# A change to a kernel

A Trainium2 kernel in raw Bass. Each change is traced through the code before it is run; then its result is given, and at the end why.

## The inputs

From the reference program:

~~~python
kernel_name = 'mk_gnn_resnorm_d2_gnn_r32_95b544'
~~~

The reference program's inputs, by name, type and shape:

~~~text
x: float32 [50000, 64]
src: int32 [100000]
dst: int32 [100000]
L0_gnn_gamma: float32 [64]
L0_gnn_beta: float32 [64]
L0_gnn_W1: float32 [128, 128]
L0_gnn_b1: float32 [128]
L0_gnn_W2: float32 [128, 64]
L0_gnn_b2: float32 [64]
L1_gnn_U: float32 [64, 64]
L1_gnn_V: float32 [64, 64]
~~~

## The kernel

This version passes the check below. Parts that the changes do not touch are left out, as marked.

~~~python
import concourse.bass as bass
from concourse import mybir
from contextlib import ExitStack
F32 = mybir.dt.float32
BF16 = mybir.dt.bfloat16
I32 = mybir.dt.int32
ALU = mybir.AluOpType
ACT = mybir.ActivationFunctionType
AX = mybir.AxisListType
N = 50000
E = 100000
C = 64
HID = 128
P = 128
EPS = 1e-5
S = 4
GE = S * P
U = 4
G = U * -(-E // (U * GE))
T = G * S
EP = G * GE
IDX_COLS = T + U * S
MW = P // 2 + 1
D = 4
DM = D * P
K = -(-(N // 2) // DM)
MP = K * DM
NP = 2 * MP
NEED = -(-(E - N + N - (K - 1) * 2 * DM + 2 * MW) // P)
NEED_STEP = 2 * DM // P
BODY_NODES = U * GE // (2 * DM)
NODES_FROM = -(-(NEED + S) // (U * S))
BODIES = G // U
NODES_HEAD = 3
Q_IN = BODY_NODES * (BODIES - NODES_FROM)
# ... lines 36 to 47 stand in the diff
    return not isinstance(g, int) or g >= 2
def gnn_kernel(nc, x, src_cols, dst_cols, dst_prev_cols, dst_next_cols, dst_rows, dst_prev_rows, dst_low,
               gamma, beta, W1, b1, W2, b2, U_t, V_t, out):
    y_dram = nc.dram_tensor("y_dram", [MP, 2 * C], F32, kind="Internal").ap()
    mask_dram = nc.dram_tensor("mask_dram", [2, EP], BF16, kind="Internal").ap()
    ctx = ExitStack()
    with ctx:
        def sb(name, shape, dt=F32):
            return ctx.enter_context(nc.sbuf_tensor(name, shape, dt))
        def sem(name):
            return ctx.enter_context(nc.semaphore(name))
        agg = sb("agg", [P, MP])
        ident = sb("ident", [P, P])
        ones = sb("ones", [P, P])
# ... lines 62 to 74 left out
        wh = sb("wh", [P, HID])
        w2 = sb("w2", [HID, C])
        b1c = sb("b1c", [P, 1])
        b1f = sb("b1f", [P, 1])
        b2c = sb("b2c", [P, 1])
        gam = sb("gam", [P, 1])
# ... lines 81 to 86 stand in the diff
        zero = sb("zero", [P, 1])
        idx = [sb(f"idx{h}", [P, 2 * S], I32) for h in range(2)]
        xx = [sb(f"xx{u}", [P, S, 2 * C]) for u in range(U)]
        xsxd = [sb(f"xsxd{u}", [P, GE]) for u in range(U)]
        masks = [sb(f"masks{u}", [P, GE], BF16) for u in range(U)]
        hid = [sb(f"hid{i}", [P, GE]) for i in range(2)]
        runmax = [sb(f"runmax{i}", [P, GE]) for i in range(2)]
        mrow = sb("mrow", [P, S, C])
        onehot = [sb(f"onehot{i}", [P, S, 2 * MW]) for i in range(2)]
# ... lines 96 to 102 stand in the diff
        std = sb("std", [P, 2, 2 * D])
        rstd = sb("rstd", [P, 2 * D])
        bank = [ctx.enter_context(nc.psum_tensor(f"bank{i}", [P, 512], F32)) for i in range(8)]
        ps_xt, ps_h, ps_m = bank[0], bank[1], bank[2]
        ps_bt = bank[3][:, :].rearrange("p (s c) -> p s c", s=S)
        ps_sel = bank[4][:, 0:S * MW].rearrange("p (s m) -> p s m", s=S)
# ... lines 109 to 115 stand in the diff
        s_edges = sem("edge_tables_loaded")
        s_weights = sem("weights_loaded")
        s_pool = sem("pool_constants")
        s_const = sem("dve_constants")
# ... lines 120 to 129 stand in the diff
        s_std = sem("std_ready")
        s_bias = sem("bias_product")
        s_wready = sem("layer0_weights_ready")
# ... lines 133 to 139 stand in the diff
        s_xs = sem("xs_copied")
        s_xd = sem("xd_scanned")
        s_h = sem("hidden_product")
        s_relu = sem("hidden_ready")
        s_m = sem("message_product")
        s_ms = sem("max_scanned")
        s_bt = sem("max_transposed")
        s_btc = sem("max_rows_copied")
        s_hot = sem("onehot_ready")
        s_sel = sem("windows_ready")
        s_add = sem("windows_added")
# ... lines 151 to 155 left out
        class NodeSems:
            def __init__(self, tag):
                self.loaded = [sem(f"{tag}_rows_loaded{i}") for i in range(2)]
                self.t = sem(f"{tag}_rows_transposed")
# ... lines 160 to 165 stand in the diff
                self.std = sem(f"{tag}_std")
                self.rstd = sem(f"{tag}_rstd")
                self.res = sem(f"{tag}_normed")
                self.clear = sem(f"{tag}_agg_cleared")
                self.stored = [sem(f"{tag}_stored{i}") for i in range(2)]
        class Step:
            def __init__(self, h, j):
                self.h, self.j = h, j
            def group(self, back):
                return self.h * 2 + (self.j - back)
            def slot(self, back):
                return (self.j - back) % 2
            def turns(self, back):
                return self.h + (self.j - back) // 2
        def node_steps_after(lag):
            return [Step(q // 2, q % 2) for q in range(Q_IN, K + 3 + lag)]
        n0, n1 = NodeSems("n0"), NodeSems("n1")
        x_flat = x.rearrange("(m r) c -> m (r c)", r=2)
        x_nodes = x_flat.rearrange("(k p j) c -> k p (j c)", p=P, j=D)
        y_nodes = y_dram.rearrange("(k p j) c -> k p (j c)", p=P, j=D)
        out_nodes = out.rearrange("(m r) c -> m (r c)", r=2).rearrange("(k p j) c -> k p (j c)", p=P, j=D)
# ... lines 187 to 194 stand in the diff
            for h in range(2):
                sp.dma_start(idx[h][:, :], src_cols[:, 2 * S * h:2 * S * (h + 1)]).then_inc(s_idx[h], 16)
# ... lines 197 to 211 stand in the diff
                sp.dma_start(idx[h][:, :],
                             src_cols[:, bass.ds(it * (U * S) + (U * S + 2 * S * h), 2 * S)]).then_inc(loaded[h], 16)
            def body0(it, reuse):
                for h in range(2):
                    for u in (2 * h, 2 * h + 1):
                        load_masks(it * U + u, u, reuse)
                    load_idx(it, h, s_gather, s_idx)
            def node_step(q, ns, src, dst, lag):
                if live(q.group(-1)):
                    if reused(q.group(-1)):
                        sp.wait_ge(ns.t, q.group(0))
                    node_load(q.group(-1), q.slot(-1), ns, src)
                if live(q.group(lag + 3)):
                    sp.wait_ge(ns.res, q.group(lag + 2))
                    sp.dma_start(dst[bass.ds(q.group(lag + 3) * -1 + (K - 1), 1), :, :].rearrange("k p c -> (k p) c"),
                                 res[q.slot(lag + 3)][:, :]).then_inc(ns.stored[q.slot(lag + 3)], 16)
            def node_load(g, i, ns, src):
                sp.dma_start(xt[i][:, :], src[bass.ds(g * -1 + (K - 1), 1), :, :].rearrange("k p c -> (k p) c")
                             ).then_inc(ns.loaded[i], 16)
            def all_stored(ns):
                for i in range(2):
                    sp.wait_ge(ns.stored[i], 16 * ((K + 1 - i) // 2))
            def nodes0(h, j):
                node_step(Step(h, j), n0, x_nodes, y_nodes, 0)
# ... lines 236 to 256 left out
            for h in range(2):
                sp.dma_start(idx[h][:, :], src_cols[:, 2 * S * h:2 * S * (h + 1)]).then_inc(s_idx1[h], 16)
# ... lines 259 to 270 left out
            for q in node_steps_after(1):
                node_step(q, n1, y_nodes, out_nodes, 1)
            all_stored(n1)
            for h in range(2):
                sp.wait_ge(s_idx[h], 16 * (BODIES + 1))
                sp.wait_ge(s_idx1[h], 16 * (BODIES + 1))
        @block.gpsimd
        def _(pool):
            pool.memset(ident[:, :], 0.0).then_inc(s_pool, 1)
            pool.memset(ones[:, :], 1.0).then_inc(s_pool, 1)
            pool.memset(zero[:, :], 0.0).then_inc(s_pool, 1)
# ... lines 282 to 285 left out
            pool.affine_select(out=ident[:, :], in_=ident[:, :], compare_op=ALU.not_equal, fill=1.0,
                               base=0, pattern=[[-1, P]], channel_multiplier=1).then_inc(s_pool, 1)
            def gather_group(it, u, table, loaded, gathered):
                h = u // 2
                if u % 2 == 0:
                    pool.wait_ge(loaded[h], it * 16 + 16)
                pool.sem_inc(s_clear, 1)
                for s in range(S):
                    col = (u % 2) * S + s
                    pool.indirect_dma_start(out=xx[u][:, s, 0:C], out_offset=None, in_=table,
                                            in_offset=bass.IndirectOffsetOnAxis(ap=idx[h][:, col:col + 1], axis=0),
# ... lines 297 to 302 stand in the diff
                    gather_group(it, u, x, s_idx, s_gather)
            for i in range(2):
                pool.wait_ge(n0.stored[i], 16 * ((K + 1 - i) // 2))
            for u in range(U):
                gather_group(0, u, y_rows, s_idx1, s_gather1)
            with pool.Fori(1, G // U) as it:
# ... lines 309 to 312 left out
        def _(act):
            for dst, s_ in ((dcol, dst_cols), (dprev, dst_prev_cols), (dnext, dst_next_cols)):
                act.dma_start(dst[:, :], s_).then_inc(s_edges, 16)
            act.dma_start(mb[:, :], dst_low.to_broadcast([P, T])).then_inc(s_edges, 16)
# ... lines 317 to 321 left out
            act.dma_start(w2[:, :], W2).then_inc(s_weights, 16)
            act.dma_start(b1c[:, :], b1).then_inc(s_weights, 16)
            for lo in (0, C):
                act.dma_start(b2c[lo:lo + C, :], b2).then_inc(s_weights, 16)
                act.dma_start(gam[lo:lo + C, :], gamma).then_inc(s_weights, 16)
                act.dma_start(bet[lo:lo + C, :], beta).then_inc(s_weights, 16)
            act.wait_ge(s_pool, 7)
            for lo in (0, C):
                act.dma_start(bdu[lo:lo + C, lo:lo + C], U_t).then_inc(s_wu, 16)
                act.dma_start(bdv[lo:lo + C, lo:lo + C], V_t).then_inc(s_wu, 16)
            act.wait_ge(s_tab, 3)
            act.dma_start(mask_dram[0:1, :].rearrange("a (p n) -> (a p) n", p=P), carry_row[:, :]
# ... lines 334 to 428 stand in the diff
                for j in range(2):
                    nodes1(it - NODES_FROM, j)
            with act.Fori(NODES_FROM + NODES_HEAD, BODIES) as it:
                for j in range(2):
                    nodes1(it - NODES_FROM, j)
            for q in node_steps_after(1):
                node_step(q, n1, 1)
        @block.vector
        def _(dve):
            dve.memset(epsc[:, :], EPS).then_inc(s_const, 1)
            for t in runmax:
                dve.memset(t[C:P, :], 0.0).then_inc(s_const, 1)
            dve.wait_ge(s_pool, 7)
            dve.tensor_copy(iota_p, iota_i[:, :]).then_inc(s_const, 1)
            dve.memset(cmat[:, :], 0.0).then_inc(s_const, 1)
            dve.wait_ge(s_const, 5)
            for lo in (0, C):
                dve.memset(cmat[lo:lo + C, lo:lo + C], -1.0 / C).then_inc(s_const, 1)
            dve.wait_ge(s_const, 7)
            dve.tensor_tensor(cmat[:, :], cmat[:, :], ident[:, :], ALU.add).then_inc(s_const, 1)
# ... lines 449 to 452 left out
            dve.tensor_scalar(reset_row[:, :], carry_row[:, :], 1.0, BIG, ALU.subtract, ALU.mult
# ... lines 454 to 460 left out
            dve.wait_ge(s_tab, 5)
            dve.tensor_tensor(rel[:, :], dcol[:, :], mb2[:, :], ALU.subtract).then_inc(s_tab, 1)
            dve.tensor_tensor(rel_end[:, :], dcol[:, :], dnext[:, :], ALU.is_equal).then_inc(s_tab, 1)
            dve.wait_ge(s_tab, 8)
# ... lines 465 to 511 stand in the diff
                    skip_runtime_bounds_check_because="half of a node's number, from a table clamped at zero")
                return starts
            def add_windows(g, ps, ready, added):
                starts = window_starts(g)
                dve.wait_ge(ready, g + 1)
                for s in range(S):
                    w = agg[:, bass.ds(starts[s], MW)]
                    if s:
                        dve.wait_ge(added, g * S + s)
                    dve.tensor_tensor(w, w, ps[:, s, :], ALU.add).then_inc(added, 1)
            def build_onehot(g, i, table, ready):
                dve.tensor_tensor(onehot[i][:, :, :],
# ... lines 524 to 573 stand in the diff
                                      rstd[:, :].unsqueeze(2).to_broadcast([P, 2 * D, C]), ALU.mult
                                      ).then_inc(ns.res, 1)
# ... lines 576 to 610 stand in the diff
                    if reuse:
                        dve.wait_ge(s_sel1, g - 1)
                    build_onehot(g, u % 2, rel, s_hot1)
                if add:
                    if not first_add:
                        dve.wait_ge(s_add1, (g - 1) * S)
                    add_windows(g - 1, ps_win[(u - 1) % 2], s_sel1, s_add1)
            def body1(it, nodes):
                for u in range(U):
                    step1(it * U + u, u, True, True, True)
                    if u % 2:
                        nodes(it - NODES_FROM, u // 2)
            for g in range(U):
                step1(g, g, True, g >= 1, g >= 2, g == 1)
            with dve.Fori(1, NODES_FROM) as it:
                body1(it, no_nodes)
            for it in range(NODES_FROM, NODES_FROM + NODES_HEAD):
                body1(it, nodes1)
            with dve.Fori(NODES_FROM + NODES_HEAD, BODIES) as it:
# ... lines 630 to 697 stand in the diff
                    for r in range(2):
                        last = pe.matmul(ps[r * C:(r + 1) * C, s, :], rows(s), hot[:, s, r * MW:(r + 1) * MW],
                                         start=True, stop=True)
# ... lines 701 to 724 stand in the diff
                              start=False, stop=True).then_inc(ns.uv, 1)
# ... lines 726 to 733 stand in the diff
            def nodes0(h, j):
                node_step(Step(h, j), n0, 0)
            def nodes1(h, j):
                node_step(Step(h, j), n1, 1)
            def no_nodes(h, j):
# ... lines 739 to 757 stand in the diff
                pe.wait_ge(s_gather1[u], it * (S * 16) + S * 16)
                pe.wait_ge(s_hot1, g + 1)
                if reuse:
                    pe.wait_ge(s_add1, (g - 1) * S)
                windows(lambda s: xx[u][:, s, 0:C], onehot[u % 2], ps_win[u % 2], s_sel1)
            def body1(it, nodes):
                for u in range(U):
                    step1(it * U + u, u, it, True)
                    if u % 2 == 0:
                        nodes(it - NODES_FROM, u // 2)
            for g in range(U):
                step1(g, g, 0, g >= 2)
            with pe.Fori(1, NODES_FROM) as it:
                body1(it, no_nodes)
            pe.wait_ge(s_wu, 64)
            for it in range(NODES_FROM, NODES_FROM + NODES_HEAD):
                body1(it, nodes1)
            with pe.Fori(NODES_FROM + NODES_HEAD, BODIES) as it:
                body1(it, nodes1)
            for q in node_steps_after(1):
                node_step(q, n1, 1)
def kernel(x, src, dst, L0_gnn_gamma, L0_gnn_beta, L0_gnn_W1, L0_gnn_b1, L0_gnn_W2, L0_gnn_b2, L1_gnn_U, L1_gnn_V):
# ... lines 780 to 818 left out
~~~

## The check

Each version is built for the chip and then run in the instruction-level simulator with its race detector on. The run must end, and the outputs must be finite and agree with the reference within bounds. A version can fail by a data race, a semaphore race, a deadlock, NaN or inf, wrong values, a read of memory that it has not written, or a refusal by the build. The simulator fills memory that was never written with NaN and refuses most reads of bytes that still belong to an earlier tile. The race detector takes semaphore waits and drains, with what follows from them, as order. Queue order serves between TensorE's matmuls and transposes, except in the row-tile case below; on another engine it does not order a compute instruction's write after an earlier compute instruction's read, whatever the distance. It also counts as data races, when nothing orders them, two engines on one PSUM bank and 32-partition quadrant, reads included; two matmuls from different row tiles of one tiling mode into one bank and quadrant; and two Pool instructions in which different Q7 cores both read or both write the same 16 partitions, the cores being counted from each operand's start partition. A wait on an engine's compute instruction covers its earlier compute instructions. Most reads of SBUF or PSUM bytes last written under another tensor's name are refused, padding included.

## Change 1, to the kernel above

~~~diff
--- before.py
+++ after.py
@@ -36,12 +36,14 @@
 assert BODY_NODES == 2 and NEED + NEED_STEP * (K - 1) <= T
 XR = N // P
 XT = N - XR * P
-XC = 5
+XC = 3
 XRC = XR // XC
-XB = 6
-XN = XRC // XB
-assert XC * XRC == XR and XB * XN == XRC
+XH = XRC // 2
+SG = 2 * XC
+assert XC * XRC == XR and 2 * XH == XRC and XRC <= 512
 BIG = 3.0e38
+def past(n):
+    return not isinstance(n, int) or n > 0
 def live(g):
     return not isinstance(g, int) or 0 <= g < K
 def reused(g):
@@ -81,6 +83,9 @@
         bet = sb("bet", [P, 1])
         bdu = sb("bdu", [P, P])
         bdv = sb("bdv", [P, P])
+        x_tail = sb("x_tail", [XT, C])
+        bn = sb("bn", [P, C, XC, 6])
+        dev = sb("dev", [P, C * SG])
         statrow = sb("statrow", [P, 2, 2, C])
         cols = sb("cols", [P, 8])
         epsc = sb("epsc", [P, 1])
@@ -96,7 +101,8 @@
         cmat = sb("cmat", [P, P])
         xt = [sb(f"xt{i}", [P, DM]) for i in range(2)]
         in_t = [sb(f"in_t{i}", [P, DM]) for i in range(2)]
-        act_t = [sb(f"act_t{i}", [P, DM]) for i in range(2)]
+        act_t = sb("act_t", [P, DM])
+        res_t = sb("res_t", [P, DM])
         sq = sb("sq", [P, DM])
         res = [sb(f"res{i}", [P, DM]) for i in range(2)]
         ssq = sb("ssq", [P, 2, 2 * D])
@@ -109,7 +115,7 @@
         iota_p = bank[4][:, 320:320 + 2 * MW]
         ps_in = bank[5]
         ps_cen = bank[6:8]
-        ps_sum, ps_ssq, ps_mean, ps_cols = bank[0], bank[1], bank[2][:, 0:C], bank[3]
+        ps_sum, ps_ssq, ps_cols = bank[0], bank[1], bank[3]
         ps_win = [b[:, 0:S * MW].rearrange("p (s m) -> p s m", s=S) for b in bank[0:2]]
         ps_uv = bank[2]
         s_xl = [sem(f"x_loaded{c}") for c in range(XC + 1)]
@@ -120,10 +126,9 @@
         s_wu = sem("weights_uv_loaded")
         s_tab = sem("tables_step")
         s_maskrows = sem("mask_rows_stored")
-        s_sum = sem("x_summed")
-        s_mean = sem("mean_ready")
-        s_cen = sem("x_centred")
-        s_sq = sem("x_squared")
+        s_bn = sem("load_statistics")
+        s_sum = sem("means_summed")
+        s_dev = sem("deviations")
         s_ssq = sem("squares_summed")
         s_st = sem("statistics_step")
         s_colp = sem("statistics_columns")
@@ -133,7 +138,8 @@
         s_aggz = sem("agg_zeroed")
         s_idx = [sem(f"idx_loaded{h}") for h in range(2)]
         s_gather = [sem(f"gathered{u}") for u in range(U)]
-        s_mask = [sem(f"masks_loaded{u}") for u in range(U)]
+        s_carry = [sem(f"carry_masks_loaded{u}") for u in range(U)]
+        s_reset = [sem(f"reset_masks_loaded{u}") for u in range(U)]
         s_clear = sem("gather_slots_clear")
         s_pre = sem("loop_rows_marked")
         s_t = sem("x_transposed")
@@ -160,6 +166,7 @@
                 self.copy = sem(f"{tag}_rows_copied")
                 self.uv = sem(f"{tag}_uv_product")
                 self.act = sem(f"{tag}_relu")
+                self.sum = sem(f"{tag}_residual")
                 self.cen = sem(f"{tag}_centred")
                 self.sq = sem(f"{tag}_squared")
                 self.ssq = sem(f"{tag}_squares_summed")
@@ -187,8 +194,12 @@
         y_rows = y_dram.rearrange("m (r c) -> (m r) c", r=2)
         x_stat = x[0:XR * P, :].rearrange("(p n) c -> p (n c)", p=P)
         xs_view = agg[:, 0:XR * C]
-        x_tail = agg[0:XT, XR * C:XR * C + C]
-        last0, last1 = G + 3, G + 1
+        def bn_field(n):
+            return bn[:, :, :, :].rearrange("p c l (e q) -> p (c l e) q", e=2)[:, :, n]
+        DEPTH = 5
+        HEAD = 2
+        def stages(g):
+            return [q for q in range(DEPTH + 1) if 0 <= g - q < G]
         block = ctx.enter_context(nc.Block())
         @block.sync
         def _(sp):
@@ -197,15 +208,15 @@
             for c in range(XC):
                 sp.dma_start(xs_view[:, c * XRC * C:(c + 1) * XRC * C],
                              x_stat[:, c * XRC * C:(c + 1) * XRC * C]).then_inc(s_xl[c], 16)
-            sp.dma_start(x_tail, x[XR * P:N, :]).then_inc(s_xl[XC], 16)
+            sp.dma_start(x_tail[:, :], x[XR * P:N, :]).then_inc(s_xl[XC], 16)
             sp.wait_ge(s_maskrows, 32)
             def load_masks(g, u, reuse):
-                if reuse:
-                    sp.wait_ge(s_ms, g - U + 1)
-                for row, lo in ((1, 0), (0, C)):
+                for row, lo, loaded, scanned in ((0, C, s_carry, s_xd), (1, 0, s_reset, s_ms)):
+                    if reuse:
+                        sp.wait_ge(scanned, g - U + 1)
                     sp.dma_start(masks[u][lo:lo + C, :],
                                  mask_dram[row:row + 1, bass.ds(g * GE, GE)].to_broadcast([C, GE])
-                                 ).then_inc(s_mask[u], 16)
+                                 ).then_inc(loaded[u], 16)
             def load_idx(it, h, gathered, loaded):
                 for u in (2 * h, 2 * h + 1):
                     sp.wait_ge(gathered[u], it * S * 16 + S * 16)
@@ -297,6 +308,10 @@
                                             ).then_inc(gathered[u], 16)
             for u in range(U):
                 gather_group(0, u, x, s_idx, s_gather)
+            pool.memset(agg[:, XR * C:MP], 0.0).then_inc(s_aggz, 1)
+            for c in range(XC):
+                pool.wait_ge(s_bn, c + 1)
+                pool.memset(agg[:, c * XRC * C:(c + 1) * XRC * C], 0.0).then_inc(s_aggz, 1)
             with pool.Fori(1, G // U) as it:
                 for u in range(U):
                     pool.wait_ge(s_t, it * U + (u - U + 1))
@@ -334,95 +349,90 @@
                           ).then_inc(s_maskrows, 16)
             act.dma_start(mask_dram[1:2, :].rearrange("a (p n) -> (a p) n", p=P), reset_row[:, :]
                           ).then_inc(s_maskrows, 16)
-            for c in range(XC):
-                act.wait_ge(s_cen, c + 1)
-                v = xs_view[:, c * XRC * C:(c + 1) * XRC * C]
-                act.activation(v, v, ACT.Square).then_inc(s_sq, 1)
-            act.wait_ge(s_cen, XC + 1)
-            act.activation(x_tail, x_tail, ACT.Square).then_inc(s_sq, 1)
-            act.wait_ge(s_st, 6)
+            act.wait_ge(s_st, 7)
             act.activation(cols[:, 2:3], cols[:, 1:2], ACT.Sqrt, bias=epsc[:, :]).then_inc(s_std, 1)
-            def mark(g, it, u, reuse):
+            def mark(g, it, u):
                 act.wait_ge(s_gather[u], it * (S * 16) + S * 16)
-                if reuse:
+                if past(g - U + 1):
                     act.wait_ge(s_t, g - U + 1)
                 for s in range(S):
                     last = act.activation(xx[u][:, s, C:2 * C], xx[u][:, s, 0:C], ACT.Copy,
                                           scale=first[:, bass.ds(g * S + s, 1)])
                 last.then_inc(s_pre, 1)
-            def step(g, it, u, stages, reuse):
-                if 1 in stages:
+            def step(g, it, u, has):
+                if 1 in has:
                     a, ua = g - 1, (u - 1) % U
                     act.wait_ge(s_t, a + 1)
-                    if reuse:
+                    if past(a - U + 2):
                         act.wait_ge(s_h, a - U + 2)
                     act.copy(xsxd[ua][0:C, :], ps_xt[0:C, :]).then_inc(s_xs, 1)
-                if 2 in stages:
+                if 2 in has:
                     b, i = g - 2, u % 2
                     act.wait_ge(s_h, b + 1)
-                    if reuse:
+                    if past(b - 1):
                         act.wait_ge(s_m, b - 1)
                     act.activation(hid[i][:, :], ps_h[:, :], ACT.Relu, bias=b1f[:, :]).then_inc(s_relu, 1)
-                if 3 in stages:
-                    d = g - 3
+                if 4 in has:
+                    d = g - 4
                     act.wait_ge(s_bt, d + 1)
-                    if reuse:
+                    if past(d):
                         act.wait_ge(s_sel, d)
                     act.copy(mrow[:, :, :], ps_bt[:, :, 0:C]).then_inc(s_btc, 1)
-                if 0 in stages:
-                    mark(g, it, u, reuse)
+                if 0 in has:
+                    mark(g, it, u)
             act.wait_ge(s_tab, 6)
-            mark(0, 0, 0, False)
+            mark(0, 0, 0)
             act.wait_ge(s_wready, 1)
-            for g in range(1, U):
-                step(g, 0, g, [q for q in range(4) if g >= q], False)
+            for g in range(1, HEAD * U):
+                step(g, g // U, g % U, stages(g))
             def node_step(q, ns, lag):
                 back = lag + 1
+                if not lag and live(q.group(1)):
+                    act.wait_ge(ns.act, q.group(0))
                 if live(q.group(back + 1)):
                     act.wait_ge(ns.ssq, q.group(back))
                     i = q.slot(back + 1)
-                    if reused(q.group(back + 1)):
+                    if past(q.group(back + 2)):
                         act.wait_ge(ns.rstd, q.group(back + 2))
                     act.activation(std[:, i, :], ssq[:, i, :], ACT.Sqrt, bias=epsc[:, :], scale=1.0 / C
                                    ).then_inc(ns.std, 1)
-                if live(q.group(lag)):
-                    r, i = q.group(lag), q.slot(lag)
-                    if reused(r):
-                        act.wait_ge(ns.cen, q.group(lag + 1))
-                    if lag:
-                        act.wait_ge(ns.uv, q.group(lag - 1))
-                        act.activation(act_t[i][:, :], ps_uv[:, :], ACT.Relu).then_inc(ns.act, 1)
-                    else:
-                        act.wait_ge(s_add, r * NEED_STEP + NEED)
-                        act.activation(act_t[i][:, :], agg[:, bass.ds(r * -DM + (K - 1) * DM, DM)], ACT.Relu,
-                                       bias=b2c[:, :]).then_inc(ns.act, 1)
-                if live(q.group(0)):
+                if not lag and live(q.group(1)):
+                    act.copy(agg[:, bass.ds(q.group(1) * -DM + (K - 1) * DM, DM)],
+                             zero[:, :].to_broadcast([P, DM])).then_inc(ns.clear, 1)
+                if not lag and live(q.group(0)):
+                    r = q.group(0)
+                    if past(r):
+                        act.wait_ge(ns.sum, r)
+                    act.wait_ge(s_add, r * NEED_STEP + NEED)
+                    act.activation(act_t[:, :], agg[:, bass.ds(r * -DM + (K - 1) * DM, DM)], ACT.Relu,
+                                   bias=b2c[:, :]).then_inc(ns.act, 1)
+                if lag and live(q.group(0)):
                     act.wait_ge(ns.t, q.group(-1))
-                    if reused(q.group(0)):
-                        act.wait_ge(ns.cen, q.group(1))
+                    if past(q.group(1)):
+                        act.wait_ge(ns.sum, q.group(1))
                     act.copy(in_t[q.slot(0)][:, :], ps_in[:, :]).then_inc(ns.copy, 1)
                 if live(q.group(back)):
                     act.wait_ge(ns.cen, q.group(back - 1))
-                    if not isinstance(q.h, int) or q.group(back) >= 1:
+                    if past(q.group(back)):
                         act.wait_ge(ns.ssq, q.group(back))
                     act.activation(sq[:, :], ps_cen[q.slot(back)][:, :], ACT.Square).then_inc(ns.sq, 1)
             def body0(it, nodes):
                 for u in range(U):
-                    step(it * U + u, it, u, range(4), True)
+                    step(it * U + u, it, u, range(DEPTH + 1))
                     if u % 2:
                         nodes(it - NODES_FROM, u // 2)
             def nodes0(h, j):
                 node_step(Step(h, j), n0, 0)
             def nodes1(h, j):
                 node_step(Step(h, j), n1, 1)
-            with act.Fori(1, NODES_FROM) as it:
+            with act.Fori(HEAD, NODES_FROM) as it:
                 body0(it, lambda h, j: None)
             for it in range(NODES_FROM, NODES_FROM + NODES_HEAD):
                 body0(it, nodes0)
             with act.Fori(NODES_FROM + NODES_HEAD, BODIES) as it:
                 body0(it, nodes0)
-            for g in range(G, last0):
-                step(g, None, g % U, [q for q in range(1, 4) if g - q < G], True)
+            for g in range(G, G + DEPTH):
+                step(g, g // U, g % U, stages(g))
             for q in node_steps_after(0):
                 node_step(q, n0, 0)
             for it in range(NODES_FROM, NODES_FROM + NODES_HEAD):
@@ -465,47 +475,64 @@
             dve.scalar_tensor_tensor(out=rel_end[:, :], in0=rel_end[:, :], scalar=-1000.0, in1=rel[:, :],
                                      op0=ALU.mult, op1=ALU.add).then_inc(s_tab, 1)
             dve.wait_ge(s_tab, 9)
-            def slots(b):
-                return b[:, 0:XB * C].rearrange("p (r c) -> p c r", c=C)
+            for c in range(XC):
+                dve.wait_ge(s_xl[c], 16)
+                v = xs_view[:, c * XRC * C:(c + 1) * XRC * C].rearrange("p (n c) -> p c n", c=C)
+                with dve.Fori(0, C // 8) as f:
+                    for k in range(8):
+                        last = dve.bn_stats(bn[:, bass.ds(f * 8 + k, 1), c, :].rearrange("p o q -> p (o q)"),
+                                            v[:, bass.ds(f * 8 + k, 1), :].rearrange("p o n -> p (o n)"))
+                dve.wait_ge(s_const, 8)
+                dve.tensor_copy(cols[:, 7:8], zero[:, :]).then_inc(s_bn, 1)
             dve.wait_ge(s_sum, 1)
-            dve.tensor_reduce(statrow[:, 0, 0, :], slots(ps_sum), AX.X, ALU.add).then_inc(s_st, 1)
+            dve.tensor_reduce(statrow[:, 0, 1, :], ps_sum[:, 0:C * SG].rearrange("p (c g) -> p c g", g=SG), AX.X,
+                              ALU.add).then_inc(s_st, 1)
             dve.wait_ge(s_st, 1)
-            for h in range(2):
-                dve.tensor_scalar(statrow[:, 0, 1 - h, :], statrow[:, 0, 0, :], 1.0 / N, None, ALU.mult
-                                  ).then_inc(s_st, 1)
-                dve.wait_ge(s_st, 2 + h)
-            dve.tensor_copy(ps_mean, statrow[:, 0, 0, :]).then_inc(s_mean, 1)
-            dve.wait_ge(s_mean, 1)
-            for c in range(XC):
-                v = xs_view[:, c * XRC * C:(c + 1) * XRC * C].rearrange("p (n c) -> p n c", c=C)
-                dve.tensor_tensor(v, v, ps_mean.unsqueeze(1).to_broadcast([P, XRC, C]), ALU.subtract
-                                  ).then_inc(s_cen, 1)
-            dve.tensor_tensor(x_tail, x_tail, ps_mean[0:XT, :], ALU.subtract).then_inc(s_cen, 1)
+            dve.scalar_tensor_tensor(out=statrow[:, 0, 0, :], in0=statrow[:, 0, 1, :], scalar=float(XH),
+                                     in1=ps_sum[:, C * SG:C * SG + C], op0=ALU.mult, op1=ALU.add).then_inc(s_st, 1)
+            dve.wait_ge(s_st, 2)
+            dve.tensor_scalar(statrow[:, 0, 1, :], statrow[:, 0, 0, :], 1.0 / N, None, ALU.mult).then_inc(s_st, 1)
+            dve.wait_ge(s_st, 3)
+            dve.tensor_copy(statrow[:, 0, 0, :], statrow[:, 0, 1, :])
+            mean = statrow[:, 0, 1, :]
+            dve.tensor_tensor(dev[:, :].rearrange("p (c g) -> p c g", g=SG),
+                              bn_field(1).rearrange("p (c g) -> p c g", g=SG),
+                              mean.unsqueeze(2).to_broadcast([P, C, SG]), ALU.subtract).then_inc(s_dev, 1)
+            dve.tensor_tensor(x_tail[:, :], x_tail[:, :], mean[0:XT, :], ALU.subtract).then_inc(s_dev, 1)
+            dve.wait_ge(s_dev, 2)
+            dve.tensor_tensor(dev[:, :], dev[:, :], dev[:, :], ALU.mult).then_inc(s_dev, 1)
+            dve.tensor_tensor(x_tail[:, :], x_tail[:, :], x_tail[:, :], ALU.mult).then_inc(s_dev, 1)
+            dve.wait_ge(s_dev, 4)
+            dve.scalar_tensor_tensor(out=dev[:, :], in0=dev[:, :], scalar=float(XH), in1=bn_field(2), op0=ALU.mult,
+                                     op1=ALU.add).then_inc(s_dev, 1)
             dve.wait_ge(s_ssq, 1)
-            dve.tensor_reduce(statrow[:, 1, 0, :], slots(ps_ssq), AX.X, ALU.add).then_inc(s_st, 1)
+            dve.tensor_reduce(statrow[:, 1, 1, :], ps_ssq[:, 0:C * SG].rearrange("p (c g) -> p c g", g=SG), AX.X,
+                              ALU.add).then_inc(s_st, 1)
             dve.wait_ge(s_st, 4)
-            dve.tensor_scalar(statrow[:, 1, 1, :], statrow[:, 1, 0, :], 1.0, None, ALU.mult).then_inc(s_st, 1)
-            dve.memset(agg[:, :], 0.0).then_inc(s_aggz, 1)
+            dve.tensor_tensor(statrow[:, 1, 0, :], statrow[:, 1, 1, :], ps_ssq[:, C * SG:C * SG + C], ALU.add
+                              ).then_inc(s_st, 1)
+            dve.wait_ge(s_st, 5)
+            dve.tensor_copy(statrow[:, 1, 1, :], statrow[:, 1, 0, :]).then_inc(s_st, 1)
             dve.wait_ge(s_colp, 1)
             dve.tensor_scalar(cols[:, 0:1], ps_cols[:, 0:1], 1.0, None, ALU.mult)
             dve.tensor_scalar(cols[:, 1:2], ps_cols[:, 1:2], 1.0 / N, None, ALU.mult).then_inc(s_st, 1)
             dve.wait_ge(s_std, 1)
             dve.reciprocal(cols[:, 3:4], cols[:, 2:3]).then_inc(s_st, 1)
-            dve.wait_ge(s_st, 7)
+            dve.wait_ge(s_st, 8)
             dve.wait_ge(s_weights, 16 * 11)
             dve.tensor_tensor(cols[:, 4:5], cols[:, 3:4], gam[:, :], ALU.mult).then_inc(s_st, 1)
             dve.tensor_tensor(wh[C:P, :], wa[C:P, :], wb[C:P, :], ALU.subtract).then_inc(s_st, 1)
-            dve.wait_ge(s_st, 9)
+            dve.wait_ge(s_st, 10)
             dve.tensor_tensor(cols[:, 5:6], cols[:, 0:1], cols[:, 4:5], ALU.mult).then_inc(s_st, 1)
-            dve.wait_ge(s_st, 10)
+            dve.wait_ge(s_st, 11)
             dve.tensor_tensor(cols[:, 6:7], bet[:, :], cols[:, 5:6], ALU.subtract).then_inc(s_st, 1)
             dve.tensor_scalar(wh[0:C, :], wb[0:C, :], cols[0:C, 4:5], None, ALU.mult)
             dve.tensor_scalar(wh[C:P, :], wh[C:P, :], cols[C:P, 4:5], None, ALU.mult).then_inc(s_st, 1)
             dve.wait_ge(s_bias, 1)
             dve.tensor_tensor(b1f[:, :], ps_cols[:, 2:3], b1c[:, :], ALU.add).then_inc(s_st, 1)
-            dve.wait_ge(s_st, 13)
-            dve.wait_ge(s_aggz, 1)
+            dve.wait_ge(s_st, 14)
             dve.memset(cols[:, 7:8], 0.0).then_inc(s_wready, 1)
+            dve.wait_ge(s_aggz, XC + 1)
             def window_starts(g):
                 _, starts = nc.values_load_multi_w_load_instructions(
                     mb[0:1, bass.ds(g * S, S)], engines=[mybir.EngineType.DVE], min_val=0, max_val=N // 2 - 1,
@@ -524,50 +551,68 @@
                                   iota_p.unsqueeze(1).to_broadcast([P, S, 2 * MW]),
                                   table[:, bass.ds(g * S, S)].unsqueeze(2).to_broadcast([P, S, 2 * MW]),
                                   ALU.is_equal).then_inc(ready, 1)
-            def step(g, it, u, stages, reuse, first_a=False, first_b=False, first_d=False):
-                if 1 in stages:
+            def step(g, it, u, has):
+                if 1 in has:
                     a, ua = g - 1, (u - 1) % U
-                    ita = it if u else it - 1
                     dve.wait_ge(s_t, a + 1)
-                    dve.wait_ge(s_mask[ua], ita * 32 + 32)
-                    if reuse:
+                    dve.wait_ge(s_carry[ua], (it if u >= 1 else it - 1) * 16 + 16)
+                    if past(a - U + 2):
                         dve.wait_ge(s_h, a - U + 2)
-                    if not first_a:
+                    start = 0.0
+                    if past(a):
                         dve.wait_ge(s_xd, a)
-                    dve.tensor_tensor_scan(
-                        xsxd[ua][C:P, :], masks[ua][C:P, :], ps_xt[C:P, :],
-                        0.0 if first_a else xsxd[(ua - 1) % U][C:P, GE - 1:GE], ALU.mult, ALU.add).then_inc(s_xd, 1)
-                if 3 in stages:
-                    d = g - 3
-                    if reuse:
+                        start = xsxd[(ua - 1) % U][C:P, GE - 1:GE]
+                    dve.tensor_tensor_scan(xsxd[ua][C:P, :], masks[ua][C:P, :], ps_xt[C:P, :], start,
+                                           ALU.mult, ALU.add).then_inc(s_xd, 1)
+                if 5 in has:
+                    d = g - 5
+                    if past(d):
                         dve.wait_ge(s_sel, d)
                     build_onehot(d, 0, rel_end, s_hot)
-                if 2 in stages:
-                    b, i = g - 2, u % 2
-                    dve.wait_ge(s_m, b + 1)
-                    if reuse:
-                        dve.wait_ge(s_bt, b - 1)
-                    if not first_b:
-                        dve.wait_ge(s_ms, b)
-                    dve.tensor_tensor_scan(
-                        runmax[i][0:C, :], masks[(u - 2) % U][0:C, :], ps_m[0:C, :],
-                        0.0 if first_b else runmax[1 - i][0:C, GE - 1:GE], ALU.add, ALU.max).then_inc(s_ms, 1)
-                if 3 in stages:
-                    if not first_d:
+                if 3 in has:
+                    c, i, uc = g - 3, (u - 3) % 2, (u - 3) % U
+                    dve.wait_ge(s_m, c + 1)
+                    dve.wait_ge(s_reset[uc], (it if u >= 3 else it - 1) * 16 + 16)
+                    if past(c - 1):
+                        dve.wait_ge(s_bt, c - 1)
+                    start = 0.0
+                    if past(c):
+                        dve.wait_ge(s_ms, c)
+                        start = runmax[1 - i][0:C, GE - 1:GE]
+                    dve.tensor_tensor_scan(runmax[i][0:C, :], masks[uc][0:C, :], ps_m[0:C, :], start,
+                                           ALU.add, ALU.max).then_inc(s_ms, 1)
+                if 5 in has:
+                    if past(d):
                         dve.wait_ge(s_add, d * S)
                     add_windows(d, ps_sel, s_sel, s_add)
-            for g in range(1, U):
-                step(g, 0, g, [q for q in range(1, 4) if g >= q], False, g == 1, g == 2, g == 3)
-            def node_step(q, ns, lag, clear):
+            for g in range(1, HEAD * U):
+                step(g, g // U, g % U, stages(g))
+            def node_step(q, ns, lag):
                 back = lag + 1
+                if live(q.group(lag)):
+                    r = q.group(lag)
+                    if past(r):
+                        dve.wait_ge(ns.cen, r)
+                    if lag:
+                        dve.wait_ge(ns.uv, q.group(lag - 1))
+                        dve.scalar_tensor_tensor(out=res_t[:, :], in0=ps_uv[:, :], scalar=0.0,
+                                                 in1=in_t[q.slot(lag)][:, :], op0=ALU.max, op1=ALU.add
+                                                 ).then_inc(ns.sum, 1)
+                    else:
+                        dve.wait_ge(ns.t, q.group(-1))
+                        dve.wait_ge(ns.act, q.group(-1))
+                        dve.tensor_tensor(res_t[:, :].rearrange("q (j p) -> q j p", j=D),
+                                          ps_in[:, :].rearrange("q (j p) -> q j p", j=D),
+                                          act_t[:, :].rearrange("q (p j) -> q j p", j=D), ALU.add
+                                          ).then_inc(ns.sum, 1)
                 if live(q.group(back + 1)):
                     i = q.slot(back + 1)
                     dve.wait_ge(ns.std, q.group(back))
-                    if not isinstance(q.h, int) or q.group(back + 1) >= 1:
+                    if past(q.group(back + 1)):
                         dve.wait_ge(ns.res, q.group(back + 1))
                     dve.reciprocal(rstd[:, :], std[:, i, :]).then_inc(ns.rstd, 1)
                     dve.wait_ge(ns.rstd, q.group(back))
-                    if reused(q.group(back + 1)):
+                    if past(q.turns(back + 1)):
                         dve.wait_ge(ns.stored[i], q.turns(back + 1) * 16)
                     dve.tensor_tensor(res[i][:, :].rearrange("p (r c) -> p r c", c=C),
                                       ps_cen[i][:, :].rearrange("p (r c) -> p r c", c=C),
@@ -576,35 +621,31 @@
                 if live(q.group(back)):
                     i = q.slot(back)
                     dve.wait_ge(ns.sq, q.group(back - 1))
-                    if reused(q.group(back)):
+                    if past(q.group(back + 1)):
                         dve.wait_ge(ns.std, q.group(back + 1))
                     dve.tensor_reduce(ssq[:, i, :], sq[:, :].rearrange("p (r c) -> p r c", c=C), AX.X, ALU.add
                                       ).then_inc(ns.ssq, 1)
-                if clear and live(q.group(1)):
-                    dve.wait_ge(ns.act, q.group(0))
-                    dve.tensor_copy(agg[:, bass.ds(q.group(1) * -DM + (K - 1) * DM, DM)],
-                                    zero[:, :].to_broadcast([P, DM])).then_inc(ns.clear, 1)
             def nodes0(h, j):
-                node_step(Step(h, j), n0, 0, True)
+                node_step(Step(h, j), n0, 0)
             def nodes1(h, j):
-                node_step(Step(h, j), n1, 1, False)
+                node_step(Step(h, j), n1, 1)
             def no_nodes(h, j):
                 pass
             def body0(it, nodes):
                 for u in range(U):
-                    step(it * U + u, it, u, range(1, 4), True)
+                    step(it * U + u, it, u, range(DEPTH + 1))
                     if u % 2:
                         nodes(it - NODES_FROM, u // 2)
-            with dve.Fori(1, NODES_FROM) as it:
+            with dve.Fori(HEAD, NODES_FROM) as it:
                 body0(it, no_nodes)
             for it in range(NODES_FROM, NODES_FROM + NODES_HEAD):
                 body0(it, nodes0)
             with dve.Fori(NODES_FROM + NODES_HEAD, BODIES) as it:
                 body0(it, nodes0)
-            for g in range(G, last0):
-                step(g, g // U, g % U, [q for q in range(1, 4) if g - q < G], True)
+            for g in range(G, G + DEPTH):
+                step(g, g // U, g % U, stages(g))
             for q in node_steps_after(0):
-                node_step(q, n0, 0, True)
+                node_step(q, n0, 0)
             dve.wait_ge(n0.clear, K)
             def step1(g, u, build, add, reuse, first_add=False):
                 if build:
@@ -630,68 +671,65 @@
                 body1(it, nodes1)
             step1(G, 0, False, True, True)
             for q in node_steps_after(1):
-                node_step(q, n1, 1, False)
+                node_step(q, n1, 1)
         @block.tensor
         def _(pe):
             pe.wait_ge(s_pool, 7)
-            def sum_rows(ps, ready, done):
-                w = XB * C
-                for c in range(XC):
-                    ready(c)
-                    v = xs_view[:, c * XRC * C:(c + 1) * XRC * C]
-                    pe.matmul(ps[:, 0:w], ones[:, :], v[:, 0:w], start=(c == 0), stop=False)
-                    with pe.Fori(1, XN) as n:
-                        pe.matmul(ps[:, 0:w], ones[:, :], xs_view[:, bass.ds(n * w + c * XRC * C, w)],
-                                  start=False, stop=False)
-                ready(XC)
-                pe.matmul(ps[:, 0:C], ones[0:XT, :], x_tail, start=False, stop=True).then_inc(done, 1)
-            sum_rows(ps_sum, lambda c: pe.wait_ge(s_xl[c], 16), s_sum)
-            sum_rows(ps_ssq, lambda c: pe.wait_ge(s_sq, c + 1), s_ssq)
-            pe.wait_ge(s_st, 5)
+            pe.wait_ge(s_bn, XC)
+            pe.matmul(ps_sum[:, 0:C * SG], ones[:, :], bn_field(1), start=True, stop=True)
+            pe.wait_ge(s_xl[XC], 16)
+            pe.matmul(ps_sum[:, C * SG:C * SG + C], ones[0:XT, :], x_tail[:, :], start=True, stop=True
+                      ).then_inc(s_sum, 1)
+            pe.wait_ge(s_dev, 5)
+            pe.matmul(ps_ssq[:, 0:C * SG], ones[:, :], dev[:, :], start=True, stop=True)
+            pe.matmul(ps_ssq[:, C * SG:C * SG + C], ones[0:XT, :], x_tail[:, :], start=True, stop=True
+                      ).then_inc(s_ssq, 1)
+            pe.wait_ge(s_st, 6)
             for q in range(2):
                 last = pe.matmul(ps_cols[:, q:q + 1], statrow[0:1, q, :, :].rearrange("p a c -> p (a c)"),
                                  ones[0:1, 0:1], start=True, stop=True)
             last.then_inc(s_colp, 1)
-            pe.wait_ge(s_st, 12)
+            pe.wait_ge(s_st, 13)
             pe.matmul(ps_cols[:, 2:3], wa[C:P, :], cols[C:P, 6:7], start=True, stop=True).then_inc(s_bias, 1)
             pe.wait_ge(s_wready, 1)
             pe.wait_ge(s_const, 8)
-            def step(g, u, stages, reuse, it=None):
-                if 1 in stages:
+            def step(g, u, has):
+                if 1 in has:
                     a, ua = g - 1, (u - 1) % U
                     pe.wait_ge(s_pre, a + 1)
-                    if reuse:
+                    if past(a):
                         pe.wait_ge(s_xs, a)
                         pe.wait_ge(s_xd, a)
                     for s in range(S):
                         last = pe.transpose(ps_xt[:, s * P:(s + 1) * P], xx[ua][:, s, :], ident[:, :])
                     last.then_inc(s_t, 1)
-                if 2 in stages:
+                if 2 in has:
                     b, i = g - 2, u % 2
                     pe.wait_ge(s_xs, b + 1)
                     pe.wait_ge(s_xd, b + 1)
-                    if reuse:
+                    if past(b):
                         pe.wait_ge(s_relu, b)
-                    pe.matmul(ps_h[:, :], wh[:, :], xsxd[(u - 2) % U][:, :], start=True, stop=True
-                              ).then_inc(s_h, 1)
-                if 3 in stages:
-                    d, j = g - 3, (u - 3) % 2
+                    pe.matmul(ps_h[:, :], wh[:, :], xsxd[(u - 2) % U][:, :], start=True, stop=True).then_inc(s_h, 1)
+                if 3 in has:
+                    c, i = g - 3, (u - 3) % 2
+                    pe.wait_ge(s_relu, c + 1)
+                    if past(c):
+                        pe.wait_ge(s_ms, c)
+                    pe.matmul(ps_m[0:C, :], w2[:, :], hid[i][:, :], start=True, stop=True).then_inc(s_m, 1)
+                if 4 in has:
+                    d, i = g - 4, u % 2
                     pe.wait_ge(s_ms, d + 1)
-                    if reuse:
+                    if past(d):
                         pe.wait_ge(s_btc, d)
                     for s in range(S):
-                        last = pe.transpose(ps_bt[:, s, :], runmax[j][:, s * P:(s + 1) * P], ident[:, :])
+                        last = pe.transpose(ps_bt[:, s, :], runmax[i][:, s * P:(s + 1) * P], ident[:, :])
                     last.then_inc(s_bt, 1)
-                if 2 in stages:
-                    pe.wait_ge(s_relu, b + 1)
-                    if reuse:
-                        pe.wait_ge(s_ms, b)
-                    pe.matmul(ps_m[0:C, :], w2[:, :], hid[i][:, :], start=True, stop=True).then_inc(s_m, 1)
-                if 3 in stages:
-                    pe.wait_ge(s_btc, d + 1)
-                    pe.wait_ge(s_hot, d + 1)
-                    if reuse:
-                        pe.wait_ge(s_add, d * S)
+                if 5 in has:
+                    e = g - 5
+                    pe.wait_ge(s_btc, e + 1)
+                    pe.wait_ge(s_hot, e + 1)
+                    if past(e * S):
+                        pe.wait_ge(s_add, e * S)
                     windows(lambda s: mrow[:, s, :], onehot[0], ps_sel, s_sel)
             def windows(rows, hot, ps, done):
                 for s in range(S):
@@ -701,24 +739,20 @@
                 last.then_inc(done, 1)
             def node_step(q, ns, lag):
                 if live(q.group(lag + 1)):
-                    e, i = q.group(lag + 1), q.slot(lag + 1)
-                    pe.wait_ge(ns.copy, q.group(lag))
-                    pe.wait_ge(ns.act, q.group(lag))
-                    if reused(e):
+                    i = q.slot(lag + 1)
+                    pe.wait_ge(ns.sum, q.group(lag))
+                    if past(q.group(lag + 2)):
                         pe.wait_ge(ns.res, q.group(lag + 2))
                     for j in range(D):
-                        a = (act_t[i][:, :].rearrange("q (j p) -> q j p", j=D) if lag else
-                             act_t[i][:, :].rearrange("q (p j) -> q j p", j=D))[:, j, :]
-                        dst = ps_cen[i][:, j * P:(j + 1) * P]
-                        pe.matmul(dst, a, cmat[:, :], start=True, stop=False)
-                        last = pe.matmul(dst, in_t[i][:, j * P:(j + 1) * P], cmat[:, :], start=False, stop=True)
+                        last = pe.matmul(ps_cen[i][:, j * P:(j + 1) * P], res_t[:, j * P:(j + 1) * P], cmat[:, :],
+                                         start=True, stop=True)
                     last.then_inc(ns.cen, 1)
                 if lag and live(q.group(1)):
                     r, i = q.group(1), q.slot(1)
                     pe.wait_ge(ns.copy, q.group(0))
                     pe.wait_ge(s_add1, r * NEED_STEP + NEED)
-                    if not isinstance(r, int) or r >= 1:
-                        pe.wait_ge(ns.act, r)
+                    if past(r):
+                        pe.wait_ge(ns.sum, r)
                     pe.matmul(ps_uv[:, :], bdu[:, :], in_t[i][:, :], start=True, stop=False)
                     pe.matmul(ps_uv[:, :].rearrange("q (j p) -> q j p", j=D), bdv[:, :],
                               agg[:, bass.ds(r * -DM + (K - 1) * DM, DM)].rearrange("q (p j) -> q j p", j=D),
@@ -726,8 +760,8 @@
                 if live(q.group(0)):
                     i = q.slot(0)
                     pe.wait_ge(ns.loaded[i], q.turns(0) * 16 + 16)
-                    if not isinstance(q.h, int) or q.group(0) >= 1:
-                        pe.wait_ge(ns.copy, q.group(0))
+                    if past(q.group(0)):
+                        pe.wait_ge(ns.copy if lag else ns.sum, q.group(0))
                     for j in range(D):
                         last = pe.transpose(ps_in[:, j * P:(j + 1) * P], xt[i][:, j * P:(j + 1) * P], ident[:, :])
                     last.then_inc(ns.t, 1)
@@ -739,19 +773,19 @@
                 pass
             def body0(it, nodes):
                 for u in range(U):
-                    step(it * U + u, u, range(1, 4), True)
+                    step(it * U + u, u, range(DEPTH + 1))
                     if u % 2 == 0:
                         nodes(it - NODES_FROM, u // 2)
-            for g in range(1, U):
-                step(g, g, [q for q in range(1, 4) if g >= q], g >= 2)
-            with pe.Fori(1, NODES_FROM) as it:
+            for g in range(1, HEAD * U):
+                step(g, g % U, stages(g))
+            with pe.Fori(HEAD, NODES_FROM) as it:
                 body0(it, no_nodes)
             for it in range(NODES_FROM, NODES_FROM + NODES_HEAD):
                 body0(it, nodes0)
             with pe.Fori(NODES_FROM + NODES_HEAD, BODIES) as it:
                 body0(it, nodes0)
-            for g in range(G, last0):
-                step(g, g % U, [q for q in range(1, 4) if g - q < G], True)
+            for g in range(G, G + DEPTH):
+                step(g, g % U, stages(g))
             for q in node_steps_after(0):
                 node_step(q, n0, 0)
             def step1(g, u, it, reuse):
~~~

### Trace

1. Hunks in order.
- Constants: XC=3, XRC=130, XH=65, SG=6; `past(n)` is true for a register or n>0.
- SBUF: new `x_tail` [80,64], `bn` [P,64,3,6], `dev` [P,384], one `act_t`, `res_t`.
- PSUM: `ps_mean` dropped.
- Semaphores: `s_bn`, `s_dev`, `s_carry`, `s_reset`, `ns.sum` added.
- `bn_field`, DEPTH=5, HEAD=2, `stages`.
- SP: mask loads split by half.
- Pool: zeroes `agg`.
- ACT: `mrow` copy moves to stage 4; ACT clears `agg`; `in_t` only for lag 1.
- DVE: `bn_stats` statistics; scans, stage 5 onehot and windows; residual into `res_t`.
- PE: new sums; stages 1 to 5; centring from `res_t`.

2. Numbers. G=4·49=196, BODIES=49, K=49, MP=25088, NEED=(50000+848+130)/128 up =399, NEED_STEP=8, NODES_FROM=26, Q_IN=46. XR·C=24960≤MP. `agg` is 100352 bytes. The change adds 256+4608+1536+2048 and drops 2048 bytes, a small growth.

3. `bn_stats` loop. Each call reads 130 elements at stride 64 and writes 6 values. `bn_field` views `(c l e) q`: c stride 18, l 6, e 3, which merges to 384 elements at step 3. The Trainium skill does not say the layout of the six values; XH=65 per half fits (count, mean, M2) twice. Index is c·6+l·2+e, so `(c g)` with g=6 matches. Mean = (65·Σmeans + tail sum)/N; M2 = Σ(65·dev² + M2) + tail. Both consistent.
Is completion signalled? `dve.tensor_copy(cols[:, 7:8], zero[:, :]).then_inc(s_bn, 1)` follows the loop, and a wait on an engine's compute instruction covers its earlier compute instructions. PE `wait_ge(s_bn, XC)` and Pool `wait_ge(s_bn, c + 1)` then order reading `bn` and zeroing `agg`. `zero` is covered by `dve.wait_ge(s_pool, 7)`.

4. Repeated writes of `cols[:, 7:8]`. Three copies, c=0,1,2, with `dve.wait_ge(s_const, 8)` between them, which is already met and names no copy. Is copy c+1 ordered after copy c? Between them stand only `s_xl[c+1]` (a DMA issued at the start) and the loop. No wait links them; it is write after write on one queue, same value. The check names write after read as unordered; for write after write it lists only waits and drains as order. The suspicion stays open, possible. The later `memset(cols[:, 7:8])` follows `s_sum`, which follows `s_bn` 3.

5. `s_st` count: reduce 1, stt 2, scale 3, reduce 4, add 5, copy 6 (PE waits 6), `cols[:,1:2]` 7 (ACT waits 7), reciprocal 8, 9, 10, 11, 12, `wh` 13 (PE waits 13), `b1f` 14. All constants agree. `dve.tensor_copy(statrow[:, 0, 0, :], ...)` overwrites what the scale op read, behind `wait_ge(s_st, 3)`. The scale op's write of `[0,1]` is behind `s_st` 2. The `dev` chain uses `s_dev` 2, 4, 5; `x_tail` is overwritten after `s_sum` 1. The second `start=True` in bank 0 clears bits only; columns 384:448 are disjoint. Each DVE op has one PSUM input at most.

6. Masks. Carry half of group g waits `s_xd` ≥ g-3, the scan of g-4; reset half waits `s_ms` ≥ g-3. DVE at u=0 reads ua=3 with (it-1)·16+16; stage 3 at g=3 has u=3, value 16. Both count correctly.

7. `mrow` and the shifted stages. At step g, ACT copies d=g-4 after `s_sel` ≥ d, i.e. windows of g-5, which PE issues in its step g after `s_btc` ≥ g-4, the copy from ACT step g-1. PE stage 4 waits `s_btc` ≥ d, also step g-1. DVE builds onehot g-5 after `s_sel` ≥ g-5 (PE step g-1). No cycle. Bank 4: `build_onehot` reads `iota_p` while `ps_sel` is written; windows e waits `s_hot` e+1 and `s_add` e·S, and build d waits `s_sel` d. Ordered. Bank 3: stage 4 first runs after `s_wready`, which follows `s_st` 14. `past` guards at g=1..7: `s_h` a-2, `s_m` b-1, `s_bt` c-1 skip only non-positive values.

8. Node timing, layer 0. Node r=0 runs at it=26. ACT waits `s_add` ≥ 399 after step 105; DVE step 104 adds d=99, reaching 400. For j=1, after step 107, 407 is needed and step 106 gives 408. DVE step 104 depends on ACT's copy in step 103. No deadlock. PE's node step after u=0 transposes group r after `ns.sum` ≥ r, made by DVE node step r-1, after step 4it-1; that needs ACT's relu r-1, same position. Centring of r-1 waits `ns.sum` ≥ r. DVE's sum r waits `cen` ≥ r, `t` ≥ r+1, `act` ≥ r+1. Closed.

9. `agg` clear on ACT. It waits `ns.act` ≥ q, so relu of q-1 is complete before the write. Could later windows touch that range? Relu waited on `s_add`, as before; the DVE adds still running target lower nodes by the NEED bound. Group 48 is cleared at q=49, inside `range(46, 52)`; DVE waits `n0.clear` K. `zero` on ACT is behind `s_pool` 7. `act_t` rewrite waits `ns.sum` ≥ r.

10. Bank 5 and `ps_cen`. Layer 0: only DVE reads `ps_in`; the next transpose waits `ns.sum`. Centring e=q-1 overwrites slot of e-2 after `ns.res` ≥ e-1. Square reads `ps_cen[slot(back)]` while DVE reads the other slot; DVE's read of group e follows `std`, `ssq`, `sq` of e. `std[i]` rewrite waits `rstd` ≥ e-1; `ssq[i]` rewrite waits `std` ≥ e-1; `past(turns)` at q=4 gives 16.

11. Layer 1. `in_t` copy r waits `sum` ≥ r-1; the uv product of r-2 precedes that sum. `ps_uv` rewrite waits `sum` ≥ r. DVE sum r=q-1 waits `uv` ≥ q, made in PE node step q, which needs `copy` ≥ q and first `res` ≥ q-3 (DVE step q-1). No cycle. Layer boundary: first `res_t` write of n1 against n0's last centring read: DVE's n0 `res` of group 48 follows `std`←`ssq`←`sq`←`cen`. First n1 transpose into bank 5 against DVE's last n0 read: PE's last centring waited `n0.sum` ≥ 49. Bank 1 as `ps_win` follows `s_relu` 196; bank 2 follows `s_ms` 196.

12. Pool position. Memsets come after the first four gathers; `s_bn` does not depend on Pool beyond `s_pool`. DVE waits `s_aggz` ≥ 4 before any add; all four increments come from Pool in one stream. The memsets start at partition 0, same cores. HEAD=2 emits `window_starts` statically for d=0..2 and five times in the tail, more register loads; builder limits are not shown.

13. Weighing. No certain fault appears: counts, banks and cycles close. Open are the unlinked rewrites of `cols[:, 7:8]` (step 4, possible race) and the assumed `bn_stats` layout and strided operands (step 3). The riskiest new access, zeroing `agg` behind the statistics reads, is closed by `pool.wait_ge(s_bn, c + 1)`. A pass is forecast narrowly, with a data race the next likeliest.

Verdict before the run: it passes the check (chance of passing: 55 in 100).

### Result

The version failed with a data race.

~~~text
RaceCondition: Single-core race (core 0)
WRITE(cols) without proper synchronization with prior op WRITE(cols) which is DVE instruction #82, but this WRITE is only synchronized with DVE instructions through #17.
Prior Instruction I-1975 : DVE TensorCopy wait:S[dve_constants]>=8 out=[dt.float32@cols_set+7:[[8, 128], [1, 1]]] in=[dt.float32@zero_set:[[1, 128], [1, 1]]]  update:S[load_statistics]++1
Current Instruction I-2121 : DVE TensorCopy wait:S[dve_constants]>=8 out=[dt.float32@cols_set+7:[[8, 128], [1, 1]]] in=[dt.float32@zero_set:[[1, 128], [1, 1]]]  update:S[load_statistics]++1
~~~

## Trying a fix

Step 4 of the trace found this fault and left it open. The message's I-1975 and I-2121 are two successive `tensor_copy` writes of `cols[:, 7:8]`: `s_const` orders neither, so the later one is synchronized only through #17, while its predecessor is #82. It needs a wait on `s_bn`.

~~~diff
--- before.py
+++ after.py
@@ -484,4 +484,6 @@
                                             v[:, bass.ds(f * 8 + k, 1), :].rearrange("p o n -> p (o n)"))
                 dve.wait_ge(s_const, 8)
+                if c:
+                    dve.wait_ge(s_bn, c)
                 dve.tensor_copy(cols[:, 7:8], zero[:, :]).then_inc(s_bn, 1)
             dve.wait_ge(s_sum, 1)
~~~

Copy c increments `s_bn` to c+1, so `wait_ge(s_bn, c)` before copies 1 and 2 orders each after its predecessor. The final memset already follows all three through `s_sum`. The waits concern earlier DVE instructions only, so they add no cycle, and no count or space changes. The risk lies in what the early stop hid: the layout and strides of `bn_stats`, and the later pipeline and node stages, whose waits close on paper. Chance of passing: 77 in 100.

The patched version passed the check.

The run confirms the repair: with `wait_ge(s_bn, c)` before copies 1 and 2 the whole check passes, `bn_stats` layout and later stages included; the patched version was not run on a chip. The patch cures the fault for the check by supplying the missing order. It gives up no part of the change. It makes the queue wait for each marker copy before the next, and no other printed place needs the same mend.

## Why change 1 failed

The deciding rule comes from the check: between compute instructions semaphore waits and drains give order, and queue order serves only between TensorE's matmuls and transposes, except in the row-tile case. The message applies this to a VectorE write after a write, whatever the value stored. Before the change the printed lines wrote `cols[:, 7:8]` once, in the `memset` that raises `s_wready`, so there was no second write to order.

A chip would likely not be harmed (not run): every copy stores the same zero, and no printed line reads `cols[:, 7:8]`.

On a chip. Only the checker objects to this; by the code and the pages no harm to the result on a chip follows (not run).

The trace in hindsight. Step 4 found the exact pair and wrote "No wait links them", then closed with "The suspicion stays open, possible." Yet the step had itself written that for a write after a write the check lists only waits and drains as order. With no wait that covers the previous copy and no drain between the copies, that already decides the race, so leaving it open had no support. "Same value" does not enter the rule. The missing order holds on every schedule, so step 13's "No certain fault appears" is false, and the race should have ranked first.

Step 13 named zeroing `agg` as the riskiest new access; the marker write was. The second doubt, the `bn_stats` layout and strided operands from step 3, was no fault: the patched version keeps both and passes. The counts in steps 2 and 5 recount correctly.

To carry over. When a change makes a loop repeat a VectorE write on the same bytes, even a dummy one that only raises a semaphore, check that a wait that covers the previous write, or a drain, stands between the two. A wait that was already met before that write, or one on a DMA that does not follow from it, does not order the two writes for the race detector.
